# A change to a kernel

A Trainium2 kernel in Tile for eight cores. Each change is traced through the code before it is run; then its result is given, and at the end why.

## The inputs

From the reference program:

~~~python
kernel_name = 'mk_macaron_d1_jaxref_r8_c379bd'
~~~

The reference program's inputs, by name, type and shape, before any split over the cores:

~~~text
L0_attn_x: bfloat16 [8, 256, 128]
L0_attn_qkv_w: bfloat16 [384, 128]
L0_attn_proj_w: bfloat16 [128, 128]
L0_attn_proj_b: bfloat16 [128]
L0_attn_slopes: bfloat16 [16]
L0_ffn_router_w: bfloat16 [128, 8]
L0_ffn_w1: bfloat16 [8, 128, 352]
L0_ffn_v1: bfloat16 [8, 128, 352]
L0_ffn_w2: bfloat16 [8, 352, 128]
L0_ffn_bias: bfloat16 [128]
~~~

## The kernel

This version passes the check below.

~~~python
import numpy as np
import ml_dtypes
import concourse.bass as bass
import concourse.tile as tile
from concourse import mybir
from concourse.masks import make_identity
from concourse.libnrt import PhysicalAddress, logical_to_physical_core_id
from concourse.kernels.custom_comms.operand import get_peer_info
F32 = mybir.dt.float32
F16 = mybir.dt.float16
BF = mybir.dt.bfloat16
U32 = mybir.dt.uint32
I32 = mybir.dt.int32
ACT = mybir.ActivationFunctionType
ALU = mybir.AluOpType
AX = mybir.AxisListType
NCORE = 8
N = 256
C = 128
H = 16
HD = 8
E = 8
F = 352
THR = 160.0
NCH = E * F // 128
ORDER_1 = """
U0 U1 E0 U2 U3 w512 t0 U4 E2 U5 U6 E1 E3 c0 U7 V5 gP2 gD0 E4 V0 gD1 E5 V3 fD0 E6 gP3
U8 gD4 E7 U9 pD5 E8 Y0 gP6 fD3 U10 E9 V10 V9 gD8 E10 V1 gD7 qP5 V2 C10 pD9 V4 C1 V6
fD4 Y3 gP10 C2 V7 V8 fD1 C6 Y4 fD2 Y1 C8 fD6 qP9 Y5 Y2 C7 fD10 Y6 fD8 Y10 fD7 Y8 Y9
R0 Y7 """
ORDER_2 = """
U0 U1 E0 V0 U2 E1 V1 pD0 t0 E2 U3 pD1 V3 E3 U4 V4 c0 E4 V2 pD3 gP2 U5 C4 V5 qD1 U6
E5 qD3 U7 qP0 fD2 Y1 E6 U8 E7 Y3 pD5 U9 gP4 E8 V9 gD6 Y0 E9 gD7 Y2 gD8 U10 C9 qP5 V8
fD4 E10 V6 gD9 V7 fD8 C6 Y4 gP10 V10 C7 fD9 Y5 Y8 fD6 C10 Y9 fD7 Y6 fD10 Y7 R0 Y10 """
def input_shard_spec():
    return {"L0_attn_x": (("core_a", "core_b", "hbm"), None, None)}
def _consts():
    ident = np.eye(128, dtype=np.float32)
    sel = np.zeros((128, 128), np.float32)
    selr = np.zeros((128, 128), np.float32)
    for r in range(128):
        j, d = (r % 32) // HD, r % HD
        sel[r, 32 * j + d] = 1.0
        if d >= 4:
            selr[r, 32 * j + d - 4] = -1.0
        else:
            selr[r, 32 * j + d + 4] = 1.0
    a_ = np.arange(128)[:, None]
    b_ = np.arange(128)[None, :]
    d_qk = np.minimum(b_ - a_, 0).astype(np.float32)
    d_kq = np.minimum(a_ - b_, 0).astype(np.float32)
    hsel = np.zeros((128, H), np.float32)
    hsel[np.arange(128), np.arange(128) // HD] = 1.0
    pos = np.arange(N)
    late = (pos >= 128).astype(np.float32)
    early = 1.0 - late
    arow = np.zeros((4, 32, 2, N), np.float32)
    arow[:, 0, 0] = late
    arow[:, 1, 1] = pos * early
    arow[:, 2, 0] = -pos * late
    arow[:, 3, 1] = early
    arow[:, 4, 1] = -1.0
    smask = np.zeros((4, 32, 4, 32), np.float32)
    aone = np.zeros((4, 32, 4, 32), np.float32)
    smask[:, 0, :, 8] = 8.0
    aone[:, 1, :, 8] = 1.0
    aone[:, 2, :, 9] = 1.0
    smask[:, 3, :, 9] = 8.0
    aone[:, 4, :, 10] = 1.0
    cb = np.concatenate([ident, sel, selr, d_qk, d_kq, hsel, arow.reshape(128, 512), smask.reshape(128, 128),
                         aone.reshape(128, 128)], axis=1).astype(ml_dtypes.bfloat16)
    inv = 1.0 / 10000.0 ** (np.arange(0, HD, 2, dtype=np.float32) / HD)
    fr = np.arange(N, dtype=np.float32)[:, None] * inv[None, :]
    cos = np.cos(fr).T
    sin = np.sin(fr).T
    rows = np.arange(128) % 4
    sc = HD ** -0.5
    trig = np.stack([cos[rows] * sc, cos[rows], sin[rows] * sc, sin[rows]], axis=1)
    trig = np.ascontiguousarray(trig.reshape(128, 4 * N)).astype(np.float32)
    return cb, trig
def kernel(tc, ins, outs):
    nc = tc.nc
    out = outs[0]
    x_in = ins["L0_attn_x"]
    cb_np, trig_np = _consts()
    cb_d = nc.inline_tensor(cb_np, name="cb_tab")
    trig_d = nc.inline_tensor(np.ascontiguousarray(trig_np[:, 0:2 * N]), name="trig_tab")
    trs_d = nc.inline_tensor(trig_np[:, 2 * N:].astype(np.float16), name="trs_tab")
    with tc.sbuf_pool(name="w", bufs=1) as wp, tc.tile_pool(name="dr", bufs=1, space=bass.MemoryType.DRAM) as dp, tc.sbuf_pool(name="s", bufs=2) as sp, \
         tc.psum_pool(name="pm", bufs=1) as pm, \
         tc.manual_schedule():
        xb = wp.tile([128, 2, C], BF, name="xb")
        nc.sync.dma_start(out=xb[:], in_=x_in[0].rearrange("(i p) d -> p i d", p=128))
        w1 = wp.tile([128, E * F], BF, name="w1")
        v1 = wp.tile([128, E * F], BF, name="v1")
        w2 = wp.tile([128, NCH, C], BF, name="w2")
        rw = wp.tile([128, E], BF, name="rw")
        nc.scalar.dma_start(out=rw[:], in_=ins["L0_ffn_router_w"][:, :])
        nc.sync.dma_start(out=w1[:].rearrange("d (e f) -> d e f", e=E), in_=ins["L0_ffn_w1"].rearrange("e d f -> d e f"))
        nc.sync.dma_start(out=v1[:].rearrange("d (e f) -> d e f", e=E), in_=ins["L0_ffn_v1"].rearrange("e d f -> d e f"))
        nc.sync.dma_start(out=w2[:], in_=ins["L0_ffn_w2"].rearrange("e f d -> (e f) d").rearrange("(p c) d -> p c d", c=NCH))
        bias = wp.tile([128, 2, C], BF, name="bias")
        nc.sync.dma_start(out=bias[:, 0, :], in_=ins["L0_ffn_bias"][None, :].broadcast_to([128, C]))
        nc.sync.dma_start(out=bias[:, 1, :], in_=ins["L0_attn_proj_b"][None, :].broadcast_to([128, C]))
        slc = wp.tile([H, 1], BF, name="slc")
        nc.sync.dma_start(out=slc[:], in_=ins["L0_attn_slopes"][:, None], allow_slow_non_contiguous=True)
        qw = wp.tile([128, 3, C], BF, name="qw")
        nc.sync.dma_start(out=qw[:], in_=ins["L0_attn_qkv_w"].rearrange("(t p) c -> p t c", p=128))
        pw = wp.tile([128, C], BF, name="pw")
        nc.sync.dma_start(out=pw[:], in_=ins["L0_attn_proj_w"][:, :])
        cb = wp.tile([128, cb_np.shape[1]], BF, name="cb")
        nc.sync.dma_start(out=cb[:], in_=cb_d[:, :])
        trig = wp.tile([128, 2 * N], F32, name="trig")
        nc.sync.dma_start(out=trig[:], in_=trig_d[:, :])
        trs = wp.tile([128, 2 * N], F16, name="trs")
        nc.sync.dma_start(out=trs[:], in_=trs_d[:, :])
        idb = wp.tile([128, 128], BF, name="idb")
        make_identity(nc, idb[:])
        c16 = wp.tile([128, 128], F16, name="c16")
        make_identity(nc, c16[:])
        id16 = c16[:]
        iot = wp.tile([128, 2, E], F32, name="iot")
        nc.gpsimd.iota(iot[:], pattern=[[0, 2], [1, E]], base=0, channel_multiplier=0, allow_small_or_imprecise_dtypes=True)
        slp = wp.tile([128, H], BF, name="slp")
        nc.scalar.dma_start(out=slp[:], in_=ins["L0_attn_slopes"][None, :].broadcast_to([128, H]))
        ident = cb[:, 0:128]
        sel = cb[:, 128:256]
        selr = cb[:, 256:384]
        d_qk = cb[:, 384:512]
        d_kq = cb[:, 512:640]
        hsel = cb[:, 640:656]
        arow = cb[:, 656:1168]
        smask = cb[:, 1168:1296]
        aone = cb[:, 1296:1424]
        nc.scalar.preload_act_table_set("natural_log_exp_and_others")
        junk = wp.tile([128, 512], BF, name="junk")
        nc.vector.memset(junk[:], 0.0)
        ones = wp.tile([128, 1], BF, name="ones")
        nc.vector.memset(ones[:], 1.0)
        epsc = wp.tile([128, 1], F32, name="epsc")
        nc.vector.memset(epsc[:], 1e-5)
        def warm(k, n=512, pool=pm, tag="m"):
            if not k:
                return
            wt = pool.tile([128, 512], F32, tag=tag, name="warm") if hasattr(pool, "tile") else pool
            for _ in range(k):
                nc.tensor.matmul(out=wt[:, 0:n], lhsT=junk[:, 0:128], rhs=junk[:, 0:n], start=True, stop=True)
        hb = wp.tile([128, C], BF, name="hb")
        half_id = wp.tile([128, 128], BF, name="half_id")
        nc.gpsimd.tensor_scalar(out=half_id[:], in0=idb[:], scalar1=0.5, scalar2=None, op0=ALU.mult)
        sl8 = wp.tile([128, H], F32, name="sl8")
        sI = wp.tile([128, H, 128], BF, name="sI")
        alhs = wp.tile([128, 4, 32], BF, name="alhs")
        neg = wp.tile([H, 1], BF, name="neg")
        wT = wp.tile([128, 3, 128], BF, name="wT")
        wP = wp.tile([128, 4, 128], BF, name="wP")
        pwp = wp.tile([128, H, 32], BF, name="pwp")
        M = wp.tile([128, 2, 128], BF, name="M")
        V = wp.tile([128, 2, H, 32], BF, name="V")
        ones32 = wp.tile([128, 32], BF, name="ones32")
        mean = wp.tile([128, 128], BF, name="mean")
        idf = wp.tile([128, 128], F32, name="idf")
        rwc = wp.tile([128, E], F32, name="rwc")
        rws = wp.tile([128, 2, E], BF, name="rws")
        nc.vector.memset(mean[:], 0.5 / C)
        nc.vector.memset(V[:], 0.0)
        nc.vector.memset(pwp[:], 0.0)
        nc.vector.memset(M[:], 0.0)
        nc.vector.memset(ones32[:], 1.0)
        make_identity(nc, idf[:])
        def scaled_ident(a, b):
            nc.gpsimd.tensor_tensor(out=sI[:, a:b, :], in0=id16.rearrange("p (o k) -> p o k", o=1).broadcast_to([128, b - a, 128]),
                                    in1=sl8[:, a:b].rearrange("p (h o) -> p h o", o=1).broadcast_to([128, b - a, 128]), op=ALU.mult)
        def pool_0():
            nc.gpsimd.tensor_scalar(out=sl8[:], in0=slp[:], scalar1=8.0, scalar2=None, op0=ALU.mult)
            scaled_ident(0, 4)
        def pool_3():
            for g in range(4):
                r = slice(32 * g, 32 * g + 32)
                nc.gpsimd.tensor_tensor(out=alhs[r], in0=smask[r].rearrange("p (h r) -> p h r", r=32),
                                        in1=slp[r, 4 * g:4 * g + 4].rearrange("p (h o) -> p h o", o=1).broadcast_to([32, 4, 32]), op=ALU.mult)
            nc.gpsimd.tensor_tensor(out=alhs[:], in0=alhs[:], in1=aone.rearrange("p (h r) -> p h r", r=32), op=ALU.add)
            nc.gpsimd.tensor_scalar(out=neg[:], in0=slc[:], scalar1=0.0, scalar2=None, op0=ALU.is_lt)
            nc.gpsimd.tensor_scalar(out=hb[:], in0=bias[:, 0, :], scalar1=0.5, scalar2=None, op0=ALU.mult)
            scaled_ident(4, H)
        def centred_router(rm):
            nc.vector.scalar_tensor_tensor(out=rwc[:], in0=rw[:], scalar=0.5, in1=rm[:], op0=ALU.mult, op1=ALU.subtract)
            nc.vector.tensor_copy(out=rws[:, 0, :], in_=rwc[:])
            nc.vector.tensor_tensor(out=rws[:, 1, :], in0=rwc[:], in1=rws[:, 0, :], op=ALU.subtract)
        def layernorm_T(y, dst, after_rstd, pe_work, meanwhile):
            st = sp.tile([128, 2, 6], F32, tag="st", name="st")
            mv = sp.tile([128, 2, 2], F32, tag="mv", name="mv")
            rstd = sp.tile([128, 2], F32, tag="rstd", name="rstd")
            xn = sp.tile([128, 2, C], F16, tag="xn", name="xn")
            for i in range(2):
                nc.vector.bn_stats(out=st[:, i, :], in_=y[i][:])
            for i in range(2):
                nc.vector.bn_aggr(out=mv[:, i, :], in_=st[:, i, :])
            lnv = sp.tile([128, 2], F32, tag="lnv", name="lnv")
            xc = sp.tile([128, C], F32, tag="xc", name="xc")
            nc.vector.tensor_scalar(out=xc[:], in0=y[1][:], scalar1=mv[:, 1, 0:1], scalar2=None, op0=ALU.subtract)
            nc.scalar.activation(out=lnv[:], in_=mv[:, :, 1], func=ACT.Ln, bias=epsc[:])
            nc.scalar.activation(out=rstd[:], in_=lnv[:], func=ACT.Exp, scale=-0.5)
            nc.scalar.activation(out=xn[:, 1, :], in_=xc[:], func=ACT.Copy, scale=rstd[:, 1:2])
            after_rstd()
            pe_work()
            meanwhile(0)
            nc.vector.tensor_scalar(out=xn[:, 0, :], in0=y[0][:], scalar1=mv[:, 0, 0:1], scalar2=rstd[:, 0:1],
                                    op0=ALU.subtract, op1=ALU.mult)
            meanwhile(1)
            ps = pm.tile([128, 2, 128], F16, tag="y", name="lnT")
            for i in range(2):
                nc.tensor.transpose(out=ps[:, i, :], in_=xn[:, i, :], identity=id16)
            warm(1, 512)
            nc.vector.tensor_copy(out=dst[:].rearrange("p (i t) -> p i t", i=2), in_=ps[:])
        vec, pool = nc.vector, nc.gpsimd
        def small(name, dt=F32, shape=(128, 2, E)):
            return sp.tile(list(shape), dt, tag=name, name=name)
        def norm(xs, xr, xdt, lg, router=None, rows=None, copy_rows=None, warms=None):
            r = {n: small(n) for n in ("mx", "z", "mk", "mk2", "th", "den", "rden", "ez", "num")}
            st, mv, rstd, lnv = small("st", shape=(128, 2, 6)), small("mv", shape=(128, 2, 2)), small("rstd", shape=(128, 2)), small("lnv", shape=(128, 2))
            xn, ix = small("xn", F16, (128, 2, C)), small("ix", U32)
            xnT = r["xnT"] = sp.tile([128, N], F16, tag="xnT", name="xnT")
            for i in range(2):
                vec.bn_stats(out=st[:, i, :], in_=xs[i])
            for i in range(2):
                vec.bn_aggr(out=mv[:, i, :], in_=st[:, i, :])
            if router:
                router()
            xrT = small("xrT" + str(xdt), xdt, (128, 2, 128))
            if xdt == F32:
                nc.scalar.copy(out=xrT[:], in_=xr)
            else:
                vec.tensor_copy(out=xrT[:], in_=xr)
            nc.scalar.activation(out=lnv[:], in_=mv[:, :, 1], func=ACT.Ln, bias=epsc[:])
            nc.scalar.activation(out=rstd[:], in_=lnv[:], func=ACT.Exp, scale=-0.5)
            nc.scalar.preload_act_table_set("gelu_and_others")
            parts = [rwc[:]] if xdt == F32 else [rws[:, 0, :], rws[:, 1, :]]
            warm(*warms[0])
            for i in range(2):
                for k, part in enumerate(parts):
                    nc.tensor.matmul(out=lg[:, i, :], lhsT=xrT[:, i, :], rhs=part, start=(i == 0 and k == 0), stop=(i == 1 and k == len(parts) - 1),
                                     skip_group_check=True)
            if copy_rows:
                copy_rows()
            warm(*warms[1])
            lnT = pm.tile([128, 2, 128], F16, tag="m", name="lnT")
            for i in range(2):
                vec.tensor_scalar(out=xn[:, i, :], in0=(rows or xs)[i], scalar1=mv[:, i, 0:1], scalar2=rstd[:, i:i + 1],
                                  op0=ALU.subtract, op1=ALU.mult)
                nc.tensor.transpose(out=lnT[:, i, :], in_=xn[:, i, :], identity=id16)
            warm(*warms[2])
            mx, z, mk, mk2 = r["mx"], r["z"], r["mk"], r["mk2"]
            for i in range(2):
                vec.max(out=mx[:, i, :], in_=lg[:, i, :])
            for i in range(2):
                vec.max_index(out=ix[:, i, :], in_max=mx[:, i, :], in_values=lg[:, i, :])
            vec.tensor_tensor(out=z[:], in0=lg[:], in1=mx[:, :, 0:1].broadcast_to([128, 2, E]), op=ALU.subtract)
            vec.tensor_copy(out=xnT[:].rearrange("p (i t) -> p i t", i=2), in_=lnT[:])
            r["rstd"] = rstd
            vec.tensor_tensor(out=mk[:], in0=iot[:], in1=ix[:, :, 0:1].broadcast_to([128, 2, E]), op=ALU.is_equal)
            vec.tensor_tensor(out=mk2[:], in0=iot[:], in1=ix[:, :, 1:2].broadcast_to([128, 2, E]), op=ALU.is_equal)
            vec.tensor_tensor(out=mk[:], in0=mk[:], in1=mk2[:], op=ALU.add)
            return r
        def ffn(r, x, pf, order, hooks, late=False):
            nb = NCH // 2
            up, vp, gs, vb, mid, hs = ([None] * nb for _ in range(6))
            xnT = r["xnT"]
            G = sp.tile([128, N], F16, tag="G", name="G")
            Gb = G[:].rearrange("p (o t) -> p o t", o=1).broadcast_to([128, 2, N])
            gx = small("gx", F16, (128, 2, E, 16))
            sm, rs, sm2 = (small(n, shape=(128, 2)) for n in ("sm", "rs", "sm2"))
            dg = small("dg", F16, (128, 2, 128))
            th, den, rden, ez, num, mk = (r[n] for n in ("th", "den", "rden", "ez", "num", "mk"))
            y, Gp = [None, None], []
            def up_proj(w, b):
                t = pf.tile([128, 2, N], F32, tag="f", name="u")
                for k in range(2):
                    nc.tensor.matmul(out=t[:, k, :], lhsT=w[:, 2 * b + k::NCH], rhs=xnT[:], start=(k == 0), stop=True, skip_group_check=True)
                return t
            def half(name):
                return sp.tile([128, 2, N], F16, tag=name, name=name, bufs=nb)
            def times(eng, name, a, b):
                t = half(name)
                eng.tensor_tensor(out=t[:], in0=a, in1=b, op=ALU.mult)
                return t
            def v(b):
                return vp[b][:] if vb[b] is None else vb[b][:]
            for i in range(2):
                nc.scalar.activation(out=th[:, i, :], in_=r["z"][:, i, :], func=ACT.Tanh, scale=r["rstd"][:, i:i + 1])
            vec.tensor_scalar(out=den[:], in0=th[:], scalar1=-1.0, scalar2=1.0, op0=ALU.mult, op1=ALU.add)
            vec.scalar_tensor_tensor(out=num[:], in0=th[:], scalar=1.0, in1=mk[:], op0=ALU.add, op1=ALU.mult)
            vec.reciprocal(out=rden[:], in_=den[:])
            def exp_sums():
                for i in range(2):
                    vec.scalar_tensor_tensor(out=ez[:, i, :], in0=th[:, i, :], scalar=1.0, in1=rden[:, i, :], op0=ALU.add, op1=ALU.mult,
                                             accum_out=sm[:, i:i + 1])
            if not late:
                exp_sums()
            if late:
                scale = rden[:].rearrange("p i (e o) -> p i e o", o=1)
            else:
                vec.scalar_tensor_tensor(out=num[:], in0=num[:], scalar=0.5, in1=rden[:], op0=ALU.mult, op1=ALU.mult)
                vec.reciprocal(out=rs[:], in_=sm[:])
                scale = rs[:].rearrange("p (i e o) -> p i e o", e=1, o=1)
            vec.tensor_tensor(out=gx[:], in0=num[:].rearrange("p i (e o) -> p i e o", o=1).broadcast_to([128, 2, E, 16]),
                              in1=scale.broadcast_to([128, 2, E, 16]), op=ALU.mult)
            if late:
                exp_sums()
            ys = [o for o in order if o[0] == "Y"]
            ds = [o for o in order if o[1] == "D"]
            acts = [o for o in order if o[0] in "EC"]
            for o in order:
                kind, b = o[0], int(o[2:] if o[1] in "DP" else o[1:])
                eng = pool if o[1] == "P" else vec
                if kind == "U":
                    up[b] = up_proj(w1, b)
                elif kind == "V":
                    vp[b] = up_proj(v1, b)
                elif kind == "E":
                    gs[b] = half("g")
                    nc.scalar.activation(out=gs[b][:], in_=up[b][:], func=ACT.Gelu)
                elif kind == "C":
                    vb[b] = half("vb")
                    nc.scalar.copy(out=vb[b][:], in_=vp[b][:])
                elif kind == "t":
                    Gp.append(pm.tile([128, 2, 128], F16, tag="m", name="Gp"))
                    for i in range(2):
                        nc.tensor.transpose(out=Gp[0][:, i, :], in_=gx[:, i, :, :].rearrange("p e o -> p (e o)"), identity=id16)
                elif kind == "c":
                    vec.tensor_copy(out=G[:].rearrange("p (i t) -> p i t", i=2), in_=Gp[0][:])
                elif kind == "g":
                    mid[b] = times(eng, "mid", gs[b][:], Gb)
                elif kind == "f":
                    hs[b] = times(eng, "h", v(b), mid[b][:])
                elif kind == "p":
                    mid[b] = times(eng, "mid", v(b), gs[b][:])
                elif kind == "q":
                    hs[b] = times(eng, "h", mid[b][:], Gb)
                elif kind == "R":
                    for i in range(2):
                        for lhsT, rhs in ((dg[:, i, :], x[:, i, :]), (dg[:, i, :], hb[:])) if late else ((idb[:], x[:, i, :]), (half_id[:], bias[:, 0, :])):
                            nc.tensor.matmul(out=y[i][:], lhsT=lhsT, rhs=rhs, start=False, stop=False)
                elif kind == "w":
                    warm(1, b, tag="y")
                elif kind == "Y":
                    first, last = o == ys[0], o == ys[-1]
                    if first:
                        y[0] = pm.tile([128, C], F32, tag="y", name="y0")
                        y[1] = pm.tile([128, C], F32, tag="m", name="y1")
                    for k, i in [(k, i) for i in range(2) for k in range(2)] if last else [(k, i) for k in range(2) for i in range(2)]:
                        nc.tensor.matmul(out=y[i][:], lhsT=hs[b][:, k, i * 128:(i + 1) * 128], rhs=w2[:, 2 * b + k, :],
                                         start=(first and k == 0), stop=(last and k == 1))
                if late and o == acts[-1]:
                    for i in range(2):
                        nc.scalar.activation(out=dg[:, i, :], in_=id16, func=ACT.Copy, scale=sm2[:, i:i + 1])
                if late and o == ds[-6]:
                    vec.tensor_scalar(out=sm2[:], in0=sm[:], scalar1=2.0, scalar2=None, op0=ALU.mult)
                if late and o == ds[-4]:
                    vec.reciprocal(out=rs[:], in_=sm2[:])
            if "end" in hooks:
                hooks["end"]()
            return (y, rs) if late else y
        def attention(y, tail):
            xnT = sp.tile([128, N], F16, tag="xnT", name="xnT")
            with tc.psum_pool(name="pa", bufs=6, reuse_waits="tile") as pa:
                w_ps = pa.tile([128, 7, 128], BF, tag="a", name="w_ps")
                wt_ps, wp_ps = w_ps[:, 0:3], w_ps[:, 3:7]
                for t in range(3):
                    nc.tensor.transpose(out=wt_ps[:, t, :], in_=qw[:, t, :], identity=ident)
                for g in range(4):
                    nc.tensor.transpose(out=wp_ps[:, g, :], in_=pwp[:, 4 * g:4 * g + 4, :].rearrange("p h r -> p (h r)"), identity=ident)
                gq0 = [pa.tile([128, 256], F32, tag="a", name="gq0")[:] for _ in range(2)]
                gqv = [None] + [pa.tile([128, 512], F32, tag="a", name="gq")[:] for _ in range(3)]
                gqq = [gq0[0]] + [t[:, 0:256] for t in gqv[1:]]
                nc.scalar.copy(out=wT[:], in_=wt_ps)
                gqk = [gq0[1]] + [t[:, 256:512] for t in gqv[1:]]
                def onto_gq(lhsT, rhs, **kw):
                    first = kw["start"]
                    nc.tensor.matmul(out=gqq[0], lhsT=lhsT(0), rhs=rhs(0)[:, 0:256], skip_group_check=True, **kw)
                    if first:
                        nc.tensor.matmul(out=gqk[0], lhsT=lhsT(0), rhs=rhs(0)[:, 256:512], skip_group_check=True, **kw)
                    for g in range(1, 4):
                        nc.tensor.matmul(out=gqv[g], lhsT=lhsT(g), rhs=rhs(g), skip_group_check=True, **kw)
                    if not first:
                        nc.tensor.matmul(out=gqk[0], lhsT=lhsT(0), rhs=rhs(0)[:, 256:512], skip_group_check=True, **kw)
                rows = [slice(32 * g, 32 * g + 32) for g in range(4)]
                def alibi_rows():
                    onto_gq(lambda g: alhs[rows[g]].rearrange("p h r -> p (h r)"), lambda g: arow[rows[g]], start=True, stop=False)
                def weight_evac():
                    nc.scalar.copy(out=wP[:], in_=wp_ps)
                xpre = sp.tile([128, 2, C], F32, tag="xpre", name="xpre")
                def residual(i):
                    vec.tensor_tensor(out=xpre[:, i, :], in0=y[i][:], in1=bias[:, 1, :], op=ALU.add)
                def pe_work():
                    warm(4, 512, gqv[3])
                    alibi_rows()
                layernorm_T(y, xnT, weight_evac, pe_work, residual)
                qkp = pa.tile([128, 2, N], F32, tag="a", name="qkp")
                xparts = sp.tile([128, 2, 2, C], BF, tag="xparts", name="xparts")
                pool.tensor_copy(out=xparts[:, 0], in_=xpre[:])
                pool.tensor_tensor(out=xparts[:, 1], in0=xpre[:], in1=xparts[:, 0], op=ALU.subtract)
                qk2 = pm.tile([128, 2, N], F32, tag="y", name="qk2")
                for dst_ps in (qkp, qk2):
                    for t in range(2):
                        nc.tensor.matmul(out=dst_ps[:, t, :], lhsT=wT[:, t, :], rhs=xnT[:], start=(t == 0), stop=True, skip_group_check=True)
                A = sp.tile([128, 512], BF, tag="A", name="A")
                B = sp.tile([128, 512], BF, tag="B", name="B")
                sq = sp.tile([128, 512], BF, tag="sq", name="sq")
                qkf = qkp[:].rearrange("p a b -> p (a b)")
                qkb = sp.tile([128, 512], BF, tag="qkb", name="qkb")
                nc.scalar.copy(out=qkb[:], in_=qk2[:].rearrange("p a b -> p (a b)"))
                nc.scalar.activation(out=sq[:], in_=qk2[:].rearrange("p a b -> p (a b)"), func=ACT.Square)
                wt = pm.tile([128, 512], F32, tag="m", name="warm")
                warm(2, 512, wt)
                warm(1, 320, wt)
                nc.vector.tensor_tensor(out=A[:], in0=qkf, in1=trig[:, 0:512], op=ALU.mult)
                onto_gq(lambda g: sel[rows[g]], lambda g: A[rows[g]], start=False, stop=False)
                warm(1, 128, wt)
                ss = pm.tile([128, 4, H], F32, tag="m", name="ss")
                nc.vector.tensor_tensor(out=B[:], in0=qkb[:], in1=trs[:], op=ALU.mult)
                onto_gq(lambda g: selr[rows[g]], lambda g: B[rows[g]], start=False, stop=True)
                for t in range(4):
                    nc.tensor.matmul(out=ss[:, t, :], lhsT=sq[:, t * 128:(t + 1) * 128], rhs=hsel, start=(t == 0), stop=True, skip_group_check=True)
                vp = pm.tile([128, 2, C], F32, tag="y", name="vp")
                for i in range(2):
                    nc.tensor.matmul(out=vp[:, i, :], lhsT=xnT[:, i * 128:(i + 1) * 128], rhs=wT[:, 2, :], start=(i == 0), stop=True,
                                     skip_group_check=True)
                q0, k0 = (sp.tile([128, 256], BF, tag=n, name=n, bufs=1)[:] for n in ("q0", "k0"))
                both = [sp.tile([128, 512], BF, tag=f"qk{g}", name=f"qk{g}", bufs=1)[:] for g in range(1, 4)]
                qs = [q0] + [t[:, 0:256] for t in both]
                ks = [k0] + [t[:, 256:512] for t in both]
                nc.scalar.copy(out=qs[0], in_=gqq[0])
                nc.vector.tensor_copy(out=ks[0], in_=gqk[0])
                nm = sp.tile([128, 1], F32, tag="nm", name="nm")
                nc.vector.tensor_reduce(out=nm[:], in_=ss[:].rearrange("p t h -> p (t h)"), axis=AX.X, op=ALU.max)
                bad = sp.tile([128, 1], BF, tag="bad", name="bad")
                nc.vector.tensor_scalar(out=bad[:], in0=nm[:], scalar1=THR, scalar2=None, op0=ALU.is_gt)
                nc.vector.tensor_copy(out=both[2], in_=gqv[3])
                nc.scalar.copy(out=both[0], in_=gqv[1])
                nc.scalar.copy(out=both[1], in_=gqv[2])
                flag = sp.tile([1, 1], I32, tag="flag", name="flag")
            with tc.psum_pool(name="pu", bufs=3, reuse_waits="tile") as pu:
                def unit(T, g, jj):
                    unit_dots(T, g, jj)
                    unit_diag(T, g, jj)
                def unit_dots(T, g, jj):
                    for i in range(2):
                        for j in (2 * jj, 2 * jj + 1):
                            nc.tensor.matmul(out=T[:, j % 2, i, :], lhsT=ks[g][32 * j:32 * j + 32, i * 128:(i + 1) * 128],
                                             rhs=qs[g][32 * j:32 * j + 32, :], start=(i == 0), stop=False, skip_group_check=True)
                def unit_diag(T, g, jj):
                    for j in (2 * jj, 2 * jj + 1):
                        for i in range(2):
                            nc.tensor.matmul(out=T[:, j % 2, i, i * 128:(i + 1) * 128], lhsT=sI[:, 4 * g + j, :], rhs=d_kq,
                                             start=False, stop=True, skip_group_check=True)
                def max_pass(S):
                    Mv = M[:].rearrange("p i (j r) -> p j i r", r=32)
                    for g in range(4):
                        for jj in range(2):
                            for i in range(2):
                                for j in (2 * jj, 2 * jj + 1):
                                    nc.tensor.matmul(out=S[:, j % 2, i, :], lhsT=qs[g][32 * j:32 * j + 32, i * 128:(i + 1) * 128],
                                                     rhs=ks[g][32 * j:32 * j + 32, :], start=(i == 0), stop=False, skip_group_check=True)
                            for j in (2 * jj, 2 * jj + 1):
                                for i in range(2):
                                    nc.tensor.matmul(out=S[:, j % 2, i, i * 128:(i + 1) * 128], lhsT=sI[:, 4 * g + j, :], rhs=d_qk,
                                                     start=False, stop=True, skip_group_check=True)
                            nc.vector.tensor_reduce(out=Mv[:, 2 * jj:2 * jj + 2, :, 10], in_=S[:], axis=AX.X, op=ALU.max)
                        Mt = pm.tile([128, 2, 128], BF, tag="m", name="Mt")
                        for i in range(2):
                            nc.tensor.transpose(out=Mt[:, i, :], in_=M[:, i, :], identity=ident)
                        nc.vector.tensor_tensor(out=qs[g], in0=Mt[:].rearrange("p i t -> p (i t)"), in1=qs[g], op=ALU.add)
                Ps = [[None, None] for _ in range(4)]
                Ts = [[None, None] for _ in range(4)]
                OD = [None] * 4
                Dn = [None] * 4
                Ov = [None] * 4
                On = [None] * 4
                def exps(g, jj, P):
                    nc.scalar.activation(out=P[:], in_=Ts[g][jj][:], func=ACT.Exp)
                def scores(*todo):
                    for g, jj in todo:
                        Ts[g][jj] = pu.tile([128, 2, 2, N], F32, tag="u", name="T")
                        unit_dots(Ts[g][jj], g, jj)
                    for g, jj in todo:
                        unit_diag(Ts[g][jj], g, jj)
                        Ps[g][jj] = sp.tile([128, 2, 2, N], BF, tag="P", name="P", bufs=5)
                        if (g, jj) != (1, 0):
                            exps(g, jj, Ps[g][jj])
                def begin():
                    scores((0, 0))
                    cnt = pm.tile([1, 1], F32, tag="m", name="cnt")
                    nc.tensor.matmul(out=cnt[:], lhsT=neg[:], rhs=ones[0:H, :], start=True, stop=False)
                    nc.tensor.matmul(out=cnt[:], lhsT=bad[:], rhs=ones[:], start=False, stop=True)
                    nc.vector.tensor_copy(out=flag[:], in_=cnt[:])
                    nc.vector.tensor_copy(out=V[:, :, :, 0:HD], in_=vp[:].rearrange("p i (h d) -> p i h d", d=HD))
                    scores((0, 1), (1, 0))
                    warm(1)
                    rv = nc.values_load(flag[0:1, 0:1], engines=(mybir.EngineType.PE, mybir.EngineType.DVE, mybir.EngineType.Activation),
                                        min_val=0, max_val=144, skip_runtime_bounds_check_because="the flag is only compared with zero")
                    with tc.If(rv > 0):
                        max_pass(Ts[0][0])
                        for g, jj in ((0, 0), (0, 1), (1, 0)):
                            unit(Ts[g][jj], g, jj)
                        for jj in range(2):
                            exps(0, jj, Ps[0][jj])
                    exps(1, 0, Ps[1][0])
                    scores((1, 1), (2, 0))
                def pv(g):
                    last = g == 3
                    OD[g] = pu.tile([128, 2, 2 * N], F32, tag="u", name="ODl") if last else \
                        pm.tile([128, 2, N], F32, tag=("m", "y")[g % 2], name="OD")
                    Ov[g], Dn[g] = OD[g][:, 0, 0:N], OD[g][:, 1, 0:N]
                    def part(kind, heads):
                        for kt in range(2):
                            for j in heads:
                                o = (Ov[g], Dn[g])[kind][32 * j:32 * j + 32, :]
                                lhsT = V[:, kt, 4 * g + j, :] if kind == 0 else ones32[:]
                                nc.tensor.matmul(out=o, lhsT=lhsT, rhs=Ps[g][j // 2][:, j % 2, kt, :],
                                                 start=(kt == 0 and (kind == 0 or last)), stop=(kt == 1), skip_group_check=True)
                    if last:
                        part(1, (0, 1))
                        part(0, (0, 1))
                        part(1, (2, 3))
                        part(0, (2, 3))
                    else:
                        part(0, range(4))
                        part(1, range(4))
                def normalize(g):
                    rec = sp.tile([128, N], F32, tag="rec", name="rec")
                    if g < 2:
                        nc.vector.reciprocal(out=rec[:], in_=Dn[g])
                    else:
                        ln = sp.tile([128, N], F32, tag="lnd", name="lnd")
                        nc.scalar.activation(out=ln[:], in_=Dn[g], func=ACT.Ln)
                        nc.scalar.activation(out=rec[:], in_=ln[:], func=ACT.Exp, scale=-1.0)
                    On[g] = sp.tile([128, N], BF, tag="On", name="On", bufs=4)
                    nc.vector.tensor_tensor(out=On[g][:], in0=Ov[g], in1=rec[:], op=ALU.mult)
                begin()
                ahead = [((2, 1), (3, 0)), ((3, 1),), (), ()]
                for g in range(4):
                    if g == 3:
                        sums = pu.tile([128, 2, C], F32, tag="u", name="sums")
                        rowsum = [sums[:, i, :] for i in range(2)]
                        for i in range(2):
                            for k in range(2):
                                nc.tensor.matmul(out=rowsum[i], lhsT=ident, rhs=xparts[:, k, i, :], start=(i == 0 and k == 0), stop=False,
                                                 skip_group_check=True)
                    pv(g)
                    normalize(g)
                    scores(*ahead[g])
                sumsT = pm.tile([128, N], F32, tag="m", name="sumsT")
                xr = sumsT[:].rearrange("p (i t) -> p i t", i=2)
                for i in range(2):
                    for k in range(2):
                        nc.tensor.matmul(out=xr[:, i, :], lhsT=xparts[:, k, i, :], rhs=ident, start=(i == 0 and k == 0), stop=False, skip_group_check=True)
                for g in range(4):
                    for i in range(2):
                        nc.tensor.matmul(out=rowsum[i], lhsT=On[g][:, i * 128:(i + 1) * 128], rhs=wP[:, g, :], start=False, stop=(g == 3),
                                         skip_group_check=True)
                    nc.tensor.matmul(out=sumsT[:], lhsT=wP[:, g, :], rhs=On[g][:], start=False, stop=(g == 3),
                                     skip_group_check=True)
                return tail(rowsum, xr, pu)
        x2 = wp.tile([128, 2, C], F16, name="x2")
        mine = [wp.tile([128, C], BF, name=f"mine{i}") for i in range(2)]
        every = [dp.tile([NCORE - 1, 128, C], BF, name=f"every{i}", addr_space="Local") for i in range(2)]
        for i in range(2):
            nc.sync.dma_start(out=every[i][:].rearrange("r p d -> p r d"),
                              in_=junk[:, 0:C].rearrange("p (o d) -> p o d", o=1).broadcast_to([128, NCORE - 1, C]))
        with tc.psum_pool(name="pf", bufs=6, reuse_waits="tile") as pf:
            xr = pf.tile([128, 2, 128], BF, tag="f", name="xr")
            rm = pf.tile([128, E], F32, tag="f", name="rm")
            lg = pf.tile([128, 2, E], F32, tag="f", name="lg")
            warm(4)
            for i in range(2):
                nc.tensor.transpose(out=xr[:, i, :], in_=xb[:, i, :], identity=idb[:])
            nc.tensor.matmul(out=rm[:], lhsT=mean[:], rhs=rw[:], start=True, stop=True)
            warm(2)
            r = norm([xb[:, i, :] for i in range(2)], xr[:], BF, lg, router=lambda: centred_router(rm), warms=((1, 256), (0,), (1, 512, pf, "f")))
            pool_0()
            def end():
                pool_3()
                nc.scalar.copy(out=pwp[:, :, 0:HD], in_=pw[:].rearrange("p (h d) -> p h d", d=HD))
                nc.scalar.preload_act_table_set("natural_log_exp_and_others")
            y = ffn(r, xb, pf, ORDER_1.split(), {"end": end})
        def to_ffn(rowsum, xr, pu):
            lg = pm.tile([128, 2, E], F32, tag="y", name="lg")
            wt = pu.tile([128, 512], F32, tag="u", name="warm")
            warm(1, 512, wt)
            def copy_rows():
                for i in range(2):
                    vec.tensor_copy(out=x2[:, i, :], in_=rowsum[i])
            return norm(rowsum, xr, F32, lg, rows=[x2[:, i, :] for i in range(2)], copy_rows=copy_rows, warms=((1, 256, wt), (1, 512, wt), (2, 448, wt)))
        r = attention(y, to_ffn)
        with tc.psum_pool(name="pf", bufs=6, reuse_waits="tile") as pf:
            y, rs = ffn(r, x2, pf, ORDER_2.split(), {}, late=True)
            vec.tensor_scalar(out=mine[0][:], in0=y[0][:], scalar1=rs[:, 0:1], scalar2=None, op0=ALU.mult)
            nc.scalar.activation(out=mine[1][:], in_=y[1][:], func=ACT.Copy, scale=rs[:, 1:2])
        with tc.collective(replica_groups=[list(range(NCORE))], shared_outs=[e[:] for e in every], sems=2) as cc:
            for arm in tc.SwitchCoreId([mybir.EngineType.Pool, mybir.EngineType.SP], n=256):
                first = arm.logical - arm.logical % NCORE
                def place(r):
                    return PhysicalAddress.from_phys(logical_to_physical_core_id(first + r, arm.node_id_4), node_id=arm.node_id_4)
                rank = arm.logical % NCORE
                to = [None] + [get_peer_info(place(r), place(0)) for r in range(1, NCORE)]
                if rank:
                    for i in range(2):
                        cc.remote_dma(every[i][rank - 1], mine[i][:], remote_sem=cc.sems[i], pid=to[rank].peer_pid,
                                      routing_id=to[rank].peer_routing_id, dma_engine_mask=to[rank].peer_dma_mask)
                else:
                    cc.wait_entry_barrier(synchronizes=[e[:] for e in every])
                    for i in range(2):
                        cc.wait_inc(cc.sems[i], sum(bin(t.peer_dma_mask).count("1") for t in to[1:]), acquire=[every[i][:]])
                    for i in range(2):
                        nc.sync.dma_start(out=out[0, i * 128:(i + 1) * 128], in_=mine[i][:])
                    for i in range(2):
                        nc.sync.dma_start(out=out[1:NCORE, i * 128:(i + 1) * 128], in_=every[i][:])
~~~

## The check

Each version is built for the chip and then run in the instruction-level simulator with its race detector on. The run must end, and the outputs must be finite and agree with the reference within bounds. A version can fail by a data race, a semaphore race, a deadlock, NaN or inf, wrong values, a read of memory that it has not written, or a refusal by the build. The simulator fills memory that was never written with NaN and refuses most reads of bytes that still belong to an earlier tile. Tile gives a tile its slot at its first write; tiles of one tag take their slots in the order in which the code first writes them, while other ready work may be reordered; a deadlock over slots is found when the kernel is built. The race detector takes semaphore waits and drains, with what follows from them, as order. Queue order serves between TensorE's matmuls and transposes, except in the row-tile case below; on another engine it does not order a compute instruction's write after an earlier compute instruction's read, whatever the distance. It also counts as data races, when nothing orders them, two engines on one PSUM bank and 32-partition quadrant, reads included; two matmuls from different row tiles of one tiling mode into one bank and quadrant; and two Pool instructions in which different Q7 cores both read or both write the same 16 partitions, the cores being counted from each operand's start partition. A wait on an engine's compute instruction covers its earlier compute instructions. Most reads of SBUF or PSUM bytes last written under another tensor's name are refused, padding included.

## Change 1, to the kernel above

~~~diff
--- before.py
+++ after.py
@@ -24,14 +24,14 @@
 THR = 160.0
 NCH = E * F // 128
 ORDER_1 = """
-U0 U1 E0 U2 U3 w512 t0 U4 E2 U5 U6 E1 E3 c0 U7 V5 gP2 gD0 E4 V0 gD1 E5 V3 fD0 E6 gP3
-U8 gD4 E7 U9 pD5 E8 Y0 gP6 fD3 U10 E9 V10 V9 gD8 E10 V1 gD7 qP5 V2 C10 pD9 V4 C1 V6
-fD4 Y3 gP10 C2 V7 V8 fD1 C6 Y4 fD2 Y1 C8 fD6 qP9 Y5 Y2 C7 fD10 Y6 fD8 Y10 fD7 Y8 Y9
-R0 Y7 """
+U0 U1 E0 U2 U3 U4 E1 U5 U6 E4 U7 t0 E2 c0 E6 V3 gP4 gD1 E3 gD2 gD6 E5 V4 pD3 V2 E7
+V6 fD4 V0 C2 qP3 V1 C0 V5 fD6 V7 C1 Y4 pD0 gP7 U8 C7 pD5 U9 U10 E8 fD1 V10 qP0 V9
+E10 fD7 Y1 gD8 C10 V8 gD10 Y7 E9 qP5 Y6 fD2 R0 Y0 fD10 C8 Y2 gD9 Y3 C9 fD8 Y10 Y5
+fD9 Y8 Y9 """
 ORDER_2 = """
 U0 U1 E0 V0 U2 E1 V1 pD0 t0 E2 U3 pD1 V3 E3 U4 V4 c0 E4 V2 pD3 gP2 U5 C4 V5 qD1 U6
 E5 qD3 U7 qP0 fD2 Y1 E6 U8 E7 Y3 pD5 U9 gP4 E8 V9 gD6 Y0 E9 gD7 Y2 gD8 U10 C9 qP5 V8
-fD4 E10 V6 gD9 V7 fD8 C6 Y4 gP10 V10 C7 fD9 Y5 Y8 fD6 C10 Y9 fD7 Y6 fD10 Y7 R0 Y10 """
+fD4 E10 V6 gD9 V7 fD8 C6 R0 Y4 gP10 V10 C7 fD9 Y5 Y8 fD6 C10 Y9 fD7 Y6 fD10 Y7 Y10 """
 def input_shard_spec():
     return {"L0_attn_x": (("core_a", "core_b", "hbm"), None, None)}
 def _consts():
~~~

### Trace

1. The hunk holds two edits, both to strings.
   - ORDER_1 (first ffn, `late` False) is wholly rewritten. `w512` goes; `R0` moves to mid-list; Y4 comes first and Y9 last. It touches the six-slot PSUM tag "f", tags "m" and "y", and SBUF tags "g", "vb", "mid", "h".
   - ORDER_2 (second ffn, `late=True`) has one token moved: `R0` goes from before the last `Y10` to between `C6` and `Y4`. It touches y0, y1, `dg`, `x2`, `hb`.

2. ORDER_1 completeness.
   - U covers 0 to 10. V is 3 4 2 6 0 1 5 7 10 9 8. E is 0 1 4 2 6 3 5 7 8 10 9.
   - mid comes from gP4 gD1 gD2 gD6 pD3 pD0 gP7 pD5 gD8 gD10 gD9. h comes from fD4 qP3 fD6 fD1 qP0 fD7 qP5 fD2 fD10 fD8 fD9.
   - Y covers all eleven.
   - Every index appears once per kind, so no chunk is lost or doubled.

3. ORDER_1 producers before consumers.
   - First: gP4 follows E4 and c0. Middle: fD7 follows gP7 and C7. Last: fD9 follows gD9 and C9, then Y9.
   - Pool entries gP4, qP3, gP7, qP0, qP5 read only gs, mid and G, all SBUF, so the PSUM ban on Pool holds.

4. Can tag "f" deadlock? Each tile is one 2 KiB bank, six slots. The first four tiles are xr, rm, lg and warm, then U0, U1 and so on. Take the strict reading that tile n waits for tile n-6.
   - U6 waits for E0, U7 for E1, V3 for E2, V4 for E3, V2 for E4, V6 for E5.
   - V0 waits for E6, V1 for E7, V5 for pD3, V7 for fD4, U8 for C2, U9 for fD6.
   - U10 waits for C0, V10 for C1, V9 for pD5, V8 for C7.
   - Each release is listed earlier, so the list order is itself a valid completion order; no cycle.

5. Tags "m" and "y" in ORDER_1. Gp is emptied by `c0` before Y4 gives y1 its slot in "m". With `w512` gone, y0 is simply the first user of "y" here. Seven C entries fit the 11 "vb" buffers.

6. Accumulation in ORDER_1. Y4 opens y0 and y1 with `start=(first and k == 0)`; R0 follows Y4, Y1, Y7, Y6 with `start=False`; Y9 closes. Its operands `idb`, `xb`, `half_id`, `bias` are all written at the top of the kernel. The early R0 is harmless in this pass.

7. ORDER_2's R0. With `late` true the operands are `((dg[:, i, :], x[:, i, :]), (dg[:, i, :], hb[:]))`. Who writes `dg`? Only `nc.scalar.activation(out=dg[:, i, :], in_=id16, func=ACT.Copy, scale=sm2[:, i:i + 1])`, guarded by `if late and o == acts[-1]`.

8. `acts` collects E and C tokens. The tail of ORDER_2 gives E10, C6, C7, C10, so `acts[-1]` is C10. The loop now runs:
   - C6: not the last act, `dg` untouched.
   - R0: four matmuls take `dg` as lhsT.
   - Y4, gP10, V10, C7, fD9, Y5, Y8, fD6.
   - C10: only here is `dg` written.

   Before the change R0 stood after C10, so the write came first.

9. Could an earlier write have filled `dg`? `dg = small("dg", F16, (128, 2, 128))` is a fresh tile per ffn call. In the first call the writing line is skipped because `late` is False. No other line names `dg`. So this tile has neither write nor slot when R0 reads it. Dependency tracking follows traced accesses, and it gives a read traced before the write no wait for it.

10. Are the other inputs of that scaling in place? `ds` ends gD9 fD8 fD9 fD6 fD7 fD10, so `sm2` is written after `ds[-6]` = gD9, before C6. `rs` is written after `ds[-4]` = fD9. `x2` and `hb` are written well before. y0 and y1 are open from Y1, so the group itself is sound; `dg` alone is missing.

11. Weighing. ORDER_1 closes in full. The ORDER_2 move makes R0 read a tile that no instruction has written, on every schedule. That is met as an unwritten read, before any NaN spreads through y into `mine` and the output; a builder complaint about the same read would be the same fault. Forecast: fails as a read of never-written memory.

Verdict before the run: it reads memory that it has not written, or goes out of bounds (chance of passing: 3 in 100).

### Result

The version read memory that it had not written, or went out of bounds.

~~~text
concourse.bass_interp.WorkerFailure: Worker process crashed during simulation: 1 (exit code 1), 2 (exit code 1), 3 (exit code 1), 4 (exit code 1), 5 (exit code 1), 6 (exit code 1), 7 (exit code 1), 8 (exit code 1)
Worker 1 raised RuntimeError: Attempt to read data for sbuf tensor dg_977 (id: 166) accessed memory that's uninitialized
(The other workers' errors are in this exception's `raised`, and on stderr.)
~~~

## Trying a fix

Steps 7 to 9 found this fault: `dg_977`, uninitialized in SBUF by the message, is their `dg`, read in ORDER_2 by `R0` before `C10`. This repair puts `R0` after `C10`; directly behind it is the earliest such place and keeps the move forward.

~~~diff
--- before.py
+++ after.py
@@ -32,5 +32,5 @@
 U0 U1 E0 V0 U2 E1 V1 pD0 t0 E2 U3 pD1 V3 E3 U4 V4 c0 E4 V2 pD3 gP2 U5 C4 V5 qD1 U6
 E5 qD3 U7 qP0 fD2 Y1 E6 U8 E7 Y3 pD5 U9 gP4 E8 V9 gD6 Y0 E9 gD7 Y2 gD8 U10 C9 qP5 V8
-fD4 E10 V6 gD9 V7 fD8 C6 R0 Y4 gP10 V10 C7 fD9 Y5 Y8 fD6 C10 Y9 fD7 Y6 fD10 Y7 Y10 """
+fD4 E10 V6 gD9 V7 fD8 C6 Y4 gP10 V10 C7 fD9 Y5 Y8 fD6 C10 R0 Y9 fD7 Y6 fD10 Y7 Y10 """
 def input_shard_spec():
     return {"L0_attn_x": (("core_a", "core_b", "hbm"), None, None)}
~~~

With `acts[-1]` equal to `C10`, both writes of `dg` are traced before `R0`, so its matmuls wait for them. `sm2` is ready since `gD9`, and y0 and y1 stay open from `Y1` to `Y10`. No tile or slot is added. What remains is a fault in the rewritten ORDER_1 that the first one hid; that risk is small beside the cure. Chance of passing: 91 in 100.

The patched version passed the check.

The run confirms that `R0` directly behind `C10` passes together with the new ORDER_1; the patched version was not run on a chip. The patch cures the fault. It gives up part of the move: `R0` no longer precedes `Y4`, yet stands five tokens earlier than in the kernel above. Any later place before `Y10` would be another place to mend.

## Why change 1 failed

Tile builds its own dependencies from the accesses traced so far, so in straight code like this it makes a read wait only for a write traced before it. Before the change `R0` stood behind the last E or C token, which protected it.

The fault is also one on a chip (not run): by the code the matmuls would load whatever bytes lay in that SBUF, and the residual and `hb` terms in y0 and y1 would be wrong.

The trace in hindsight. The forecast was right; steps 8 and 9 decided it and hold. The result bears out step 11, and the message comes from simulation, so the build did not refuse the version. The patched version keeps the new ORDER_1, and its pass agrees with steps 2 to 6: the build finds no slot deadlock, and the early `R0` of the first pass does no harm.

To carry over. When a token moves in an issue-order string, look up which operands its branch takes under each flag and which token triggers their write. Here `R0` needs nothing late in the first pass, but needs `dg`, written at the last E or C token, in the second.
